# A change to a kernel

A Trainium2 kernel in Tile. Each change is traced through the code before it is run; then its result is given, and at the end why.

## The inputs

From the reference program:

~~~python
kernel_name = 'mk_seq_preln_d2_jaxref_r8_639f72'
~~~

The reference program's inputs, by name, type and shape:

~~~text
L0_attn_x: float32 [16, 512, 128]
L0_attn_W_in: float32 [512, 128]
L0_attn_conv_w: float32 [256, 1, 4]
L0_attn_conv_b: float32 [256]
L0_attn_A_log: float32 [256, 16]
L0_attn_D: float32 [256]
L0_attn_W_out: float32 [128, 256]
L0_ffn_Wp: float32 [128, 128]
L0_ffn_bp: float32 [128]
L0_ffn_We: float32 [8, 128, 128]
L0_ffn_be: float32 [8, 128]
L0_ffn_Vg: float32 [8, 128, 64]
L1_attn_W_DQ: float32 [128, 32]
L1_attn_W_UQ: float32 [32, 128]
L1_attn_W_QR: float32 [32, 64]
L1_attn_W_DKV: float32 [128, 32]
L1_attn_W_UK: float32 [32, 128]
L1_attn_W_UV: float32 [32, 128]
L1_attn_W_KR: float32 [128, 4]
L1_attn_W_O: float32 [128, 128]
L1_ffn_w1_w: float32 [512, 128]
L1_ffn_w1_s: float32 [512]
L1_ffn_w2_w: float32 [512, 128]
L1_ffn_w2_s: float32 [512]
L1_ffn_h1_w: float32 [512, 512]
L1_ffn_h1_s: float32 [512]
L1_ffn_h2_w: float32 [512, 512]
L1_ffn_h2_s: float32 [512]
L1_ffn_w3_w: float32 [128, 512]
L1_ffn_w3_s: float32 [128]
~~~

## The kernel

This version passes the check below. Parts that the changes do not touch are left out, as marked.

~~~python
import math
from contextlib import ExitStack
import concourse.bass as bass
import concourse.tile as tile
from concourse import mybir, bass_isa
from concourse.masks import make_identity
from concourse._compat import with_exitstack
F32 = mybir.dt.float32
F32R = mybir.dt.float32r
AF = mybir.ActivationFunctionType
ALU = mybir.AluOpType
AX = mybir.AxisListType
PSUM = bass.MemoryType.PSUM
P = 128
NB = 16
S = 512
NT = S // P
DM = 128
# ... lines 19 to 28 stand in the diff
        getattr(inst, "ins", inst), getattr(prev, "ins", prev).name,
        mybir.DependencyInfo(mybir.DependencyClass.NoSync, mybir.DependencyReason.DATA),
        reason="table order",
    )
@with_exitstack
def kernel_body(
    ctx: ExitStack,
    tc: tile.TileContext,
    x: bass.AP,
    w_in: bass.AP,
    conv_row: bass.AP,
    ssm_vec: bass.AP,
    w_out: bass.AP,
    vgt: bass.AP,
    wexp: bass.AP,
    bexp: bass.AP,
    w_lat: bass.AP,
    w_q: bass.AP,
    w_k: bass.AP,
    sel: bass.AP,
    w_uv: bass.AP,
    w_o: bass.AP,
    tab_k: bass.AP,
    tab_q: bass.AP,
    w12: bass.AP,
    h1: bass.AP,
    h2: bass.AP,
    w3: bass.AP,
    ffn_vec: bass.AP,
    out: bass.AP,
):
    nc = tc.nc
    xr = x.rearrange("(b t p) d -> b p t d", p=P, t=NT)
    outr = out.rearrange("(b t p) d -> b p t d", p=P, t=NT)
# ... lines 63 to 102 stand in the diff
        for t in range(NT):
            nc.vector.bn_stats(st[:, t, :], xt[:, t, :])
        for t in range(NT):
            nc.vector.bn_aggr(mv[:, t, :], st[:, t, :])
        ve = ln.tile([P, NT], F32, tag="ve", name=f"ve_{name}")
        nc.vector.tensor_scalar_add(ve, mv[:, :, 1], EPS)
        rstd = ln.tile([P, NT], F32, tag="rstd", name=f"rstd_{name}")
        nc.gpsimd.tensor_tensor(rstd, ve, mhalf, ALU.pow)
        xn = ln.tile([P, NT, DM], F32, tag="xn", name=f"xn_{name}")
        for t in range(NT):
            nc.vector.tensor_scalar(
                xn[:, t, :], xt[:, t, :], mv[:, t, 0:1], rstd[:, t : t + 1],
                ALU.subtract, ALU.mult,
            )
        ps = psum.tile([P, S], F32, tag="msc", name=f"lnT_{name}")
        for t in range(NT):
            nc.tensor.transpose(ps[:, t * P : (t + 1) * P], xn[:, t, :], ident)
        return ps
    rw = []
    wn = []
# ... lines 123 to 329 stand in the diff
        shape = list(src.shape)
        parts = [ffnw.tile(shape, F32R, tag=f"{name}{i}", name=f"{name}{i}") for i in range(2)]
        flat = [p.rearrange("p k c -> p (k c)") if len(shape) == 3 else p for p in parts]
        sf = src.rearrange("p k c -> p (k c)") if len(shape) == 3 else src
        for c in range(0, sf.shape[1], S):
            st = stage.tile([P, S], F32, tag="wst", name=f"{name}st{c}")
            nc.sync.dma_start(out=st, in_=sf[:, c : c + S])
            nc.gpsimd.tensor_copy(flat[0][:, c : c + S], st)
            nc.gpsimd.tensor_sub(flat[1][:, c : c + S], st, flat[0][:, c : c + S].bitcast(F32))
        return parts
    wst = ctx.enter_context(tc.tile_pool(name="wst", bufs=1))
    w12p = load_parts(w12, "w12", wst)
    h1p = load_parts(h1, "h1", wst)
    h2p = load_parts(h2, "h2", wst)
    w3p = load_parts(w3, "w3", wst)
    with ExitStack() as sc:
        work = sc.enter_context(tc.tile_pool(name="workC", bufs=2))
        esb = sc.enter_context(tc.tile_pool(name="esb", bufs=3))
        psum = sc.enter_context(tc.tile_pool(name="psC", bufs=1, space=PSUM))
        cmask2 = work.tile([P, 2, P], F32, tag="cmask2", name="cmask2", bufs=1)
        nc.gpsimd.memset(cmask2, 1.0)
        nc.gpsimd.affine_select(
            out=cmask2, in_=cmask2, pattern=[[0, 2], [1, P]], compare_op=ALU.is_ge,
            fill=0.0, base=0, channel_multiplier=-1,
        )
        vts = []
        for i in range(2):
            v = work.tile([P, NT, NH, 32], F32, tag=f"v{i}", name=f"v{i}", bufs=1)
            nc.gpsimd.memset(v, 0.0)
            nc.gpsimd.memset(v[:, :, :, DH : DH + 1], 1.0)
            vts.append(v)
        def project(b, got):
            ps = layernorm_t(xs[b], psum, f"c{b}")
            xT = work.tile([P, S], F32, tag="xT", name=f"xT{b}")
            nc.scalar.copy(xT, ps)
            yield
            pl = psum.tile([96, S], F32, tag="msc", name=f"pl{b}")
            nc.tensor.matmul(pl, wlat_sb, xT, start=True, stop=True)
            cc = work.tile([96, S], F32, tag="cc", name=f"cc{b}")
            nc.vector.tensor_mul(cc, pl, tabk_sb)
            yield
            pq = psum.tile([P, S], F32, tag="msc", name=f"pq{b}")
            nc.tensor.matmul(pq, wq_sb[64:96, 0:P], cc[64:96, :], start=True, stop=True)
            qr = work.tile([P, S], F32, tag="qr", name=f"qr{b}")
            nc.vector.tensor_mul(qr, pq, tabq_sb)
            yield
            v = vts[b % 2]
            pv = psum.tile([P, NT, NH, DH], F32, tag="msc", name=f"pv{b}")
            for t in range(NT):
                nc.tensor.matmul(
                    pv[:, t, :, :], cc[0:32, t * P : (t + 1) * P], wuv_sb,
                    start=True, stop=True,
                )
            nc.scalar.copy(
                v.rearrange("p t h d -> p (t h) d")[:, :, 0:DH],
                pv.rearrange("p t h d -> p (t h) d"),
            )
            yield
            qT = work.tile([P, 4, S], F32, tag="qT", name=f"qT{b}")
            kT = work.tile([P, 4, S], F32, tag="kT", name=f"kT{b}")
            got.extend([qT, kT, v])
            for g in range(4):
                pq = psum.tile([P, S], F32, tag="msc", name=f"pqg{b}_{g}")
                nc.tensor.matmul(
                    pq, wq_sb[64:96, (1 + g) * P : (2 + g) * P], cc[64:96, :],
                    start=True, stop=False,
                )
                nc.tensor.matmul(
                    pq, sel_sb[:, g * P : (g + 1) * P], qr, start=False, stop=True
                )
                nc.scalar.copy(qT[:, g, :], pq)
                yield
                pk = psum.tile([P, S], F32, tag="msc", name=f"pkg{b}_{g}")
                nc.tensor.matmul(
                    pk, wk_sb[:, g * P : (g + 1) * P], cc[0:40, :], start=True, stop=True
                )
                nc.vector.tensor_copy(kT[:, g, :], pk)
                yield
        OFF = [0, 512, 1024, 896]
        NCOL = 1280
        def scores(b, got, heads):
            qT, kT, _ = got
            pss = [
                psum.tile([P, 3 * S], F32, tag="sc", name=f"sc{b}_{h}", bufs=2) for h in heads
            ]
            for j in range(NT):
                for h, ps in zip(heads, pss):
                    g, r = h // 4, 32 * (h % 4)
                    nc.tensor.matmul(
                        ps[:, OFF[j] : OFF[j] + S - j * P],
                        kT[r : r + 32, g, j * P : (j + 1) * P],
                        qT[r : r + 32, g, j * P :],
                        start=True, stop=True, tile_position=(r, 0),
                    )
            es = []
            for h, ps in zip(heads, pss):
                e = esb.tile([P, NCOL], F32, tag="e", name=f"e{b}_{h}")
                nc.vector.tensor_scalar(e, ps[:, 0:NCOL], 80.0, -80.0, ALU.min, ALU.max)
                nc.scalar.activation(e, e, AF.Exp, scale=RSQ)
                for lo, step in ((0, S), (896, P)):
                    d = e[:, lo : lo + 2 * step].rearrange("p (a c) -> p a c", c=step)
                    nc.gpsimd.tensor_mul(d[:, :, 0:P], d[:, :, 0:P], cmask2)
                es.append(e)
            return es
        def values(av, got, heads, es):
            v = got[2]
            for j in range(NT):
                for h, e in zip(heads, es):
                    r = 32 * (h % 4)
                    nc.tensor.matmul(
                        av[r : r + 32, j * P :], v[:, j, h, :],
                        e[:, OFF[j] : OFF[j] + S - j * P],
                        start=(j == 0), stop=(j == NT - 1), tile_position=(0, r),
                    )
        def normalise(b, g, av, attn):
            oT = work.tile([P, S], F32, tag="oT", name=f"oT{b}_{g}")
            nc.scalar.copy(oT, av)
            pn = psum.tile([P, NT, 4, 32], F32, tag="msc", name=f"pn{b}_{g}")
            for t in range(NT):
                nc.tensor.transpose(pn[:, t, :, :], oT[:, t * P : (t + 1) * P], ident)
            rs = work.tile([P, NT, 4], F32, tag="rs", name=f"rs{b}_{g}")
            nc.vector.reciprocal(rs, pn[:, :, :, DH])
            nc.vector.tensor_mul(
                attn.rearrange("p t (h d) -> p t h d", d=DH)[:, :, 4 * g : 4 * g + 4, :],
                pn[:, :, :, 0:DH],
                rs.unsqueeze(3).to_broadcast([P, NT, 4, DH]),
            )
        def attend(b, got, nextp):
            attn = work.tile([P, NT, DM], F32, tag="attn", name=f"attn{b}")
            avs = {}
            last = None
            def finish(heads, es):
                g = heads[0] // 4
                if g not in avs:
                    avs[g] = psum.tile([P, S], F32, tag="av", name=f"av{b}_{g}")
                values(avs[g], got, heads, es)
                if heads[1] % 4 == 3:
                    normalise(b, g, avs[g], attn)
            for pr in range(NH // 2):
                heads = [2 * pr, 2 * pr + 1]
                es = scores(b, got, heads)
                if last is not None:
                    finish(*last)
                last = (heads, es)
                for _ in range(2):
                    next(nextp, None)
            finish(*last)
            for _ in nextp:
                pass
            pt = psum.tile([P, S], F32, tag="msc", name=f"pt{b}")
            for t in range(NT):
                nc.tensor.transpose(pt[:, t * P : (t + 1) * P], attn[:, t, :], ident)
            aT = work.tile([P, S], F32, tag="aT", name=f"aT{b}")
            nc.scalar.copy(aT, pt)
            po = psum.tile([P, NT, DM], F32, tag="msc", name=f"poc{b}")
            for t in range(NT):
                nc.tensor.matmul(
                    po[:, t, :], aT[:, t * P : (t + 1) * P], wo_sb, start=True, stop=True
                )
            nc.vector.tensor_add(xs[b], po, xs[b])
        got = []
        for _ in project(0, got):
            pass
        for b in range(NB):
            ngot = []
            nextp = project(b + 1, ngot) if b + 1 < NB else iter(())
            attend(b, got, nextp)
            got = ngot
    with ExitStack() as sd:
        work = sd.enter_context(tc.tile_pool(name="workD", bufs=2))
# ... lines 500 to 531 stand in the diff
                work.tile([P, 4, S], F32R, tag=f"hin{i}", name=f"hin{b}_{i}", bufs=3)
                for i in range(2)
# ... lines 534 to 551 stand in the diff
                work.tile([P, 4, S], F32R, tag=f"hin{i}", name=f"h{li}_{b}_{i}", bufs=3)
                for i in range(2)
# ... lines 554 to 573 stand in the diff
            for t in range(NT):
                nc.tensor.transpose(pt[:, t, :], oT[:, t * P : (t + 1) * P], ident)
            ot = work.tile([P, NT, DM], F32, tag="ot", name=f"ot{b}")
            nc.vector.tensor_add(ot, pt, xs[b])
            nc.sync.dma_start(out=outr[b], in_=ot)
        NPR = NB // 2
        xin, hin = {}, {}
        for b in (0, 1):
            xin[b] = stage_in(b)
        for b in (0, 1):
            hin[b] = stage_gate(b, xin[b])
        for p in range(NPR):
            bs = (2 * p, 2 * p + 1)
            nx = (2 * p + 2, 2 * p + 3) if p + 1 < NPR else ()
            for b in bs:
                hin[b] = stage_hid(b, 2, h1p, hin[b])
            for b in nx:
                xin[b] = stage_in(b)
            for b in bs:
                hin[b] = stage_hid(b, 3, h2p, hin[b])
            for b in nx:
                hin[b] = stage_gate(b, xin[b])
            for b in bs:
                stage_out(b, hin[b])
def _rope_tables():
    import numpy as np
    inv = (np.float32(10000.0) ** (-np.arange(0, 4, 2, dtype=np.float32) / np.float32(4))).astype(np.float32)
    ang = (np.arange(S, dtype=np.float32)[:, None] * inv).astype(np.float32).astype(np.float64)
    cos = np.repeat(np.cos(ang).T, 2, axis=0)
    sin = np.repeat(np.sin(ang).T, 2, axis=0)
    sin[0::2] = -sin[0::2]
    return cos.astype(np.float32), sin.astype(np.float32)
def _layout(i):
    import numpy as np
    f = np.float32
    swap = [1, 0, 3, 2]
    cos, sin = _rope_tables()
    a = {}
    a["x"] = i["L0_attn_x"].reshape(NB * S, DM)
    a["w_in"] = i["L0_attn_W_in"].T
    a["conv_row"] = i["L0_attn_conv_w"][:, 0, :].T.reshape(NK * 256)
    a["ssm_vec"] = np.concatenate(
        [
            i["L0_attn_conv_b"].reshape(2, P).T,
            i["L0_attn_D"].reshape(2, P).T,
            i["L0_attn_A_log"].reshape(2, P, NS).transpose(1, 0, 2).reshape(P, 2 * NS),
        ],
        axis=1,
    )
    a["w_out"] = i["L0_attn_W_out"].T.reshape(2, P, DM).transpose(1, 0, 2)
    a["vgt"] = i["L0_ffn_Vg"].transpose(2, 0, 1)
    a["wexp"] = np.concatenate(
        [i["L0_ffn_Wp"].T, i["L0_ffn_We"].transpose(2, 0, 1).reshape(DM, NE * DM)], axis=1
    )
    a["bexp"] = np.concatenate([i["L0_ffn_be"], i["L0_ffn_bp"][None]], axis=0)
    kr = i["L1_attn_W_KR"]
    lat = np.zeros((DM, 96), f)
    lat[:, 0:32] = i["L1_attn_W_DKV"]
# ... lines 632 to 634 left out
    a["w_lat"] = lat
# ... lines 636 to 644 left out
    sel = np.zeros((P, 4, 4, 32), f)
    for d in range(4):
        wk[32 + d, :, :, DH + d] = 1.0
        wk[36 + d, :, :, DH + d] = 1.0
        for h in range(NH):
            sel[4 * h + d, h // 4, h % 4, DH + d] = 1.0
            sel[64 + 4 * h + d, h // 4, h % 4, DH + d] = 1.0
    a["w_q"] = wq.reshape(32, 5 * P)
    a["w_k"] = wk.reshape(40, 4 * P)
    a["sel"] = sel.reshape(P, 4 * P)
    a["w_uv"] = i["L1_attn_W_UV"]
    a["w_o"] = i["L1_attn_W_O"]
# ... lines 657 to 661 left out
    a["tab_k"] = tk
    a["tab_q"] = np.concatenate([np.tile(cos, (NH, 1)), np.tile(sin, (NH, 1))], axis=0)
# ... lines 664 to 666 left out
    a["w3"] = i["L1_ffn_w3_w"].T.reshape(4, P, DM).transpose(1, 0, 2)
# ... lines 668 to 672 left out
def kernel(**inputs):
# ... lines 674 to 679 left out
    arrays, args = {}, []
    for name, a in _layout({k: _np.asarray(v) for k, v in inputs.items()}).items():
        arrays[f"in_{name}_dram"] = a
        args.append(nc.dram_tensor(f"in_{name}_dram", a.shape, _mybir.dt.from_np(a.dtype), kind="ExternalInput").ap())
    args.append(nc.dram_tensor("out_0_dram", (NB * S, DM), F32, kind="ExternalOutput").ap())
    with _tile.TileContext(nc) as tc:
        kernel_body(tc, *args)
    r = _run(nc, [arrays], core_ids=[0])
    return r.results[0]["out_0_dram"].reshape(NB, S, DM)
~~~

## The check

Each version is built for the chip and then run in the instruction-level simulator with its race detector on. The run must end, and the outputs must be finite and agree with the reference within bounds. A version can fail by a data race, a semaphore race, a deadlock, NaN or inf, wrong values, a read of memory that it has not written, or a refusal by the build. The simulator fills memory that was never written with NaN and refuses most reads of bytes that still belong to an earlier tile. Tile gives a tile its slot at its first write; tiles of one tag take their slots in the order in which the code first writes them, while other ready work may be reordered; a deadlock over slots is found when the kernel is built.

## Change 1, to the kernel above

~~~diff
--- before.py
+++ after.py
@@ -19,10 +19,14 @@
 NS = 16
 NK = 4
 NE = 8
-NG = 4
 NH = 16
 DH = 8
 EPS = 1e-5
+GROUPS = [list(range(0, 8)), list(range(8, 14)), [14, 15]]
+SUMS = (4, 4, 4, 4)
+NHT = 7
+S3AT = (2, 3, 4, 5, 7, 9, 11, 13, 15)
+S1AT = (14, 15, 20)
 RSQ = 1.0 / math.sqrt(12.0)
 def after(tc, inst, prev):
     tc.add_manual_dep(
@@ -63,40 +67,40 @@
     const = ctx.enter_context(tc.tile_pool(name="const", bufs=1))
     persist = ctx.enter_context(tc.tile_pool(name="persist", bufs=1))
     ln = ctx.enter_context(tc.tile_pool(name="ln", bufs=2))
+    dram = ctx.enter_context(tc.tile_pool(name="dram", bufs=1, space=bass.MemoryType.DRAM))
     def load(src, eng, name, shape=None, at=0, pool=const):
         t = pool.tile(list(shape or src.shape), F32, tag=name, name=name)
         n = src.shape[0]
         eng.dma_start(out=t[at : at + n], in_=src)
         return t
+    table = [None]
+    def act(*args, **kw):
+        i = nc.scalar.activation(*args, **kw)
+        if table[0] is not None:
+            after(tc, i, table[0])
+        table[0] = i
+        return i
+    def split(hi, lo, src):
+        nc.scalar.copy(hi, src)
+        nc.vector.tensor_sub(lo, src, hi.bitcast(F32))
+    PASSES = ((0, 0), (0, 1), (1, 0))
+    def products(pm, terms):
+        n = len(terms) * len(PASSES)
+        i = 0
+        for lp, rp in terms:
+            for a, c in PASSES:
+                nc.tensor.matmul(pm, lp[a], rp[c], start=(i == 0), stop=(i == n - 1))
+                i += 1
     xs = []
     for b in range(NB):
         xt = persist.tile([P, NT, DM], F32, tag=f"x{b}", name=f"x{b}")
         xs.append(xt)
     nc.sync.dma_start(out=xs[0], in_=xr[0])
-    win_sb = load(w_in, nc.sync, "win_sb")
-    cvw_sb = const.tile([P, NK, 256], F32, tag="cvw_sb", name="cvw_sb")
-    nc.gpsimd.dma_start(
-        out=cvw_sb.rearrange("p k c -> p (k c)"), in_=conv_row.partition_broadcast(P)
-    )
-    sv_sb = load(ssm_vec, nc.sync, "sv_sb")
-    wout_sb = load(w_out, nc.sync, "wout_sb")
-    vgt_sb = load(vgt, nc.sync, "vgt_sb")
-    for b in range(1, NB):
-        nc.sync.dma_start(out=xs[b], in_=xr[b])
+    nc.sync.dma_start(out=xs[1], in_=xr[1])
     ident = const.tile([P, P], F32, tag="ident", name="ident")
     make_identity(nc, ident)
     mhalf = const.tile([P, NT], F32, tag="mhalf", name="mhalf")
     nc.gpsimd.memset(mhalf, -0.5)
-    wexp_sb = load(wexp, nc.gpsimd, "wexp_sb")
-    bexp_sb = load(bexp, nc.gpsimd, "bexp_sb")
-    wlat_sb = load(w_lat, nc.gpsimd, "wlat_sb")
-    wq_sb = load(w_q, nc.gpsimd, "wq_sb", [96, w_q.shape[1]], at=64)
-    wk_sb = load(w_k, nc.gpsimd, "wk_sb")
-    sel_sb = load(sel, nc.gpsimd, "sel_sb")
-    wuv_sb = load(w_uv, nc.gpsimd, "wuv_sb")
-    wo_sb = load(w_o, nc.gpsimd, "wo_sb")
-    tabk_sb = load(tab_k, nc.gpsimd, "tabk_sb")
-    tabq_sb = load(tab_q, nc.gpsimd, "tabq_sb")
     def layernorm_t(xt, psum, name):
         st = ln.tile([P, NT, 6], F32, tag="st", name=f"st_{name}")
         mv = ln.tile([P, NT, 2], F32, tag="mv", name=f"mv_{name}")
@@ -123,207 +127,324 @@
     top1 = []
     waug = persist.tile([P, NB * NT, NE + 1], F32, tag="waug", name="waug")
     nc.gpsimd.memset(waug[:, :, NE : NE + 1], 1.0)
-    rmax = persist.tile([P, NB // NG], F32, tag="rmax", name="rmax")
-    ltri = const.tile([P, NE, NE], F32, tag="ltri", name="ltri")
-    nc.gpsimd.memset(ltri, 0.0)
-    for e in range(1, NE):
-        nc.gpsimd.memset(ltri[:, e, 0:e], 1.0)
-    with ExitStack() as xn2_scope:
-        xn2p = xn2_scope.enter_context(tc.tile_pool(name="xn2p", bufs=1))
-        xn2T = [None] * NB
-        gate = xn2_scope.enter_context(tc.tile_pool(name="gate", bufs=2))
-        with ExitStack() as sa:
-            wk1 = sa.enter_context(tc.tile_pool(name="wk1", bufs=1))
-            work = sa.enter_context(tc.tile_pool(name="work", bufs=2))
-            scan = sa.enter_context(tc.tile_pool(name="scan", bufs=4))
-            psum = sa.enter_context(tc.tile_pool(name="psA", bufs=2, space=PSUM))
-            wcv = wk1.tile([P, NK, 256], F32, tag="wcv", name="wcv")
+    rmax = persist.tile([P, len(GROUPS)], F32, tag="rmax", name="rmax")
+    xn2d = [
+        dram.tile([P, 2, S], F32, tag=f"xn2d{b}", name=f"xn2d{b}") for b in range(NB)
+    ]
+    with ExitStack() as sa:
+        wk1 = sa.enter_context(tc.tile_pool(name="wk1", bufs=1))
+        work = sa.enter_context(tc.tile_pool(name="work", bufs=2))
+        psum = sa.enter_context(tc.tile_pool(name="psA", bufs=2, space=PSUM))
+        mresp = [wk1.tile([P, NE, DM], F32R, tag=f"mres{i}", name=f"mres{i}") for i in range(2)]
+        wcvp = [wk1.tile([P, NK, 256], F32R, tag=f"wcv{i}", name=f"wcv{i}") for i in range(2)]
+        wrsp = [wk1.tile([P, 256], F32R, tag=f"wrs{i}", name=f"wrs{i}") for i in range(2)]
+        sv_sb = load(ssm_vec, nc.sync, "sv_sb", pool=wk1)
+        wout_sb = wk1.tile(list(w_out.shape), F32, tag="wout_sb", name="wout_sb")
+        na = wk1.tile([P, 2 * NS], F32, tag="na", name="na")
+        cb = sv_sb[:, 0:2]
+        dd = sv_sb[:, 2:4]
+        with ExitStack() as sp:
+            prep = sp.enter_context(tc.tile_pool(name="prep", bufs=1))
+            win_sb = load(w_in, nc.sync, "win_sb", pool=prep)
+            cvw_sb = prep.tile([P, NK, 256], F32, tag="cvw_sb", name="cvw_sb")
+            nc.gpsimd.dma_start(
+                out=cvw_sb.rearrange("p k c -> p (k c)"), in_=conv_row.partition_broadcast(P)
+            )
+            vgt_sb = load(vgt, nc.sync, "vgt_sb", pool=prep)
+            nc.sync.dma_start(out=wout_sb, in_=w_out)
             for k in range(NK):
-                nc.vector.tensor_mul(wcv[:, k, :], cvw_sb[:, k, :], win_sb[:, 0:256])
-            cb = sv_sb[:, 0:2]
-            dd = sv_sb[:, 2:4]
-            na = wk1.tile([P, 2 * NS], F32, tag="na", name="na")
-            nc.scalar.activation(na, sv_sb[:, 4 : 4 + 2 * NS], AF.Exp)
+                nc.vector.tensor_mul(cvw_sb[:, k, :], cvw_sb[:, k, :], win_sb[:, 0:256])
+            split(wcvp[0], wcvp[1], cvw_sb)
+            split(wrsp[0], wrsp[1], win_sb[:, 256:512])
+            act(na, sv_sb[:, 4 : 4 + 2 * NS], AF.Exp)
             nc.vector.tensor_scalar_mul(na, na, -1.0)
-            mres = wk1.tile([P, NE, DM], F32, tag="mres", name="mres")
+            mres = prep.tile([P, NE, DM], F32, tag="mres", name="mres")
             for e in range(NE):
-                pm = psum.tile([P, DM], F32, tag="msc", name=f"pm{e}")
+                pm = psum.tile([P, DM], F32, tag="mm", name=f"pm{e}", bufs=3)
                 nc.tensor.matmul(pm, vgt_sb[:, e, :], vgt_sb[:, e, :], start=True, stop=True)
                 nc.vector.tensor_sub(mres[:, e, :], ident, pm)
-            def stage1(b):
+            split(mresp[0], mresp[1], mres)
+        for b in range(2, NB):
+            nc.sync.dma_start(out=xs[b], in_=xr[b])
+        gate = sa.enter_context(tc.tile_pool(name="gate", bufs=1))
+        onec = wk1.tile([P, 2, 32], F32, tag="onec", name="onec")
+        nc.gpsimd.memset(onec, 0.0)
+        for r in range(2):
+            nc.gpsimd.memset(onec[:, r, r : r + 1], 1.0)
+        NAT, NBX = 4, 3
+        ats, bxs, xnps = [], [], []
+        for i in range(NAT):
+            a_ = wk1.tile([P, 2, S + 1], F32, tag=f"at{i}", name=f"at{i}")
+            nc.gpsimd.memset(a_[:, :, S : S + 1], 0.0)
+            ats.append(a_)
+        for i in range(NBX):
+            a_ = wk1.tile([P, 2, S + 1], F32, tag=f"bx{i}", name=f"bx{i}")
+            nc.gpsimd.memset(a_[:, :, S : S + 1], 0.0)
+            bxs.append(a_)
+        for i in range(2):
+            pair = [
+                wk1.tile([P, S + 4], F32R, tag=f"xnp{i}_{j}", name=f"xnp{i}_{j}") for j in range(2)
+            ]
+            for j in range(2):
+                nc.gpsimd.memset(pair[j][:, 0:4].bitcast(F32), 0.0)
+            xnps.append(pair)
+        count = {"at": 0, "bx": 0}
+        def stage1(p):
+            for i in range(2):
+                b = 2 * p + i
                 ps = layernorm_t(xs[b], psum, f"a{b}")
-                xnT = work.tile([P, S + NK - 1], F32, tag="xnT", name=f"xnT{b}")
-                nc.gpsimd.memset(xnT[:, 0 : NK - 1], 0.0)
-                nc.scalar.copy(xnT[:, NK - 1 :], ps)
-                xc = work.tile([P, 2, S], F32, tag="xc", name=f"xc{b}")
-                sres = work.tile([P, 2, S], F32, tag="sres", name=f"sres{b}")
+                xnp = xnps[i]
+                split(xnp[0][:, 4 : S + 4], xnp[1][:, 4 : S + 4], ps)
+                yield
+            xc = [work.tile([P, 2, S], F32, tag="xc", name=f"xc{p}_{h}", bufs=3) for h in range(2)]
+            sres = [work.tile([P, 2, S], F32, tag="sres", name=f"sres{p}_{h}", bufs=4) for h in range(2)]
+            for i in range(2):
+                xnp = xnps[i]
                 for h in range(2):
-                    pc = psum.tile([P, S], F32, tag="cv", name=f"pc{b}_{h}")
-                    for k in range(NK):
-                        nc.tensor.matmul(
-                            pc, wcv[:, k, h * P : (h + 1) * P], xnT[:, k : k + S],
-                            start=(k == 0), stop=(k == NK - 1),
-                        )
-                    nc.scalar.activation(xc[:, h, :], pc, AF.Silu, bias=cb[:, h : h + 1])
-                for h in range(2):
-                    pr = psum.tile([P, S], F32, tag="cv", name=f"pr{b}_{h}")
-                    nc.tensor.matmul(
-                        pr, win_sb[:, (2 + h) * P : (3 + h) * P], xnT[:, NK - 1 :],
-                        start=True, stop=True,
-                    )
-                    nc.scalar.activation(sres[:, h, :], pr, AF.Silu)
-                ex = work.tile([P, 2, S], F32, tag="ex", name=f"ex{b}")
-                nc.scalar.activation(ex, xc, AF.Exp, scale=-1.0)
-                nc.scalar.activation(ex, ex, AF.Ln, bias=1.0)
-                delta = ex
-                nc.gpsimd.tensor_add(delta, ex, xc)
-                bx = work.tile([P, 2, S], F32, tag="bx", name=f"bx{b}")
-                nc.gpsimd.tensor_mul(bx, xc, xc)
-                return xc, sres, delta, bx
-            def stage2(b, s1):
-                xc, sres, delta, bx = s1
-                for h in range(2):
-                    ys = psum.tile([P, S], F32, tag="ys", name=f"ys{b}_{h}")
-                    for n in range(NS):
-                        at = scan.tile([P, S], F32, tag="at", name=f"at{b}_{h}_{n}")
-                        nc.scalar.activation(
-                            at, delta[:, h, :], AF.Exp,
+                    pc = psum.tile([P, S], F32, tag="mm", name=f"pc{p}_{i}_{h}", bufs=3)
+                    products(pc, [
+                        ([w[:, k, h * P : (h + 1) * P] for w in wcvp],
+                         [x[:, k + 1 : k + 1 + S] for x in xnp])
+                        for k in range(NK)
+                    ])
+                    act(xc[h][:, i, :], pc, AF.Silu, bias=cb[:, h : h + 1])
+                    pr = psum.tile([P, S], F32, tag="mm", name=f"pr{p}_{i}_{h}", bufs=3)
+                    products(pr, [
+                        ([w[:, h * P : (h + 1) * P] for w in wrsp],
+                         [x[:, 4 : 4 + S] for x in xnp])
+                    ])
+                    act(sres[h][:, i, :], pr, AF.Silu)
+            delta, bx = [], []
+            for h in range(2):
+                d = work.tile([P, 2, S], F32, tag="delta", name=f"delta{p}_{h}", bufs=3)
+                act(d, xc[h], AF.Exp, scale=-1.0)
+                delta.append(d)
+            for h in range(2):
+                act(delta[h], delta[h], AF.Ln, bias=1.0)
+                nc.vector.tensor_add(delta[h], delta[h], xc[h])
+                q = bxs[count["bx"] % NBX]
+                count["bx"] += 1
+                nc.scalar.activation(q[:, :, 0:S], xc[h], AF.Square)
+                bx.append(q)
+            s1s[p] = (xc, sres, delta, bx)
+            yield
+        def stage2(p):
+            xc, sres, delta, bx = s1s[p]
+            for h in range(2):
+                ys = [
+                    psum.tile([P, S], F32, tag="ys", name=f"ys{p}_{h}_{i}", bufs=3)
+                    for i in range(2)
+                ]
+                hts = []
+                n = 0
+                for gi, g in enumerate(SUMS):
+                    hs = []
+                    for j in range(g):
+                        at = ats[count["at"] % NAT]
+                        count["at"] += 1
+                        act(
+                            at[:, :, 0:S], delta[h], AF.Exp,
                             scale=na[:, h * NS + n : h * NS + n + 1],
                         )
-                        ht = scan.tile([P, S], F32, tag="ht", name=f"ht{b}_{h}_{n}")
+                        ht = work.tile([P, 2 * (S + 1)], F32, tag="ht", name=f"ht{p}_{h}_{n}", bufs=NHT)
                         nc.vector.tensor_tensor_scan(
-                            ht, at, bx[:, h, :], 0.0, ALU.mult, ALU.add
+                            ht[:, 0 : 2 * S + 1],
+                            at.rearrange("p i s -> p (i s)")[:, 0 : 2 * S + 1],
+                            bx[h].rearrange("p i s -> p (i s)")[:, 0 : 2 * S + 1],
+                            0.0, ALU.mult, ALU.add,
                         )
-                        nc.tensor.matmul(ys, ident, ht, start=(n == 0), stop=(n == NS - 1))
+                        n += 1
+                        hs.append(ht)
+                        if j % 2 == 1:
+                            nc.gpsimd.dma_start(
+                                out=hs[j - 1][:, 0 : 2 * S + 1], in_=ht[:, 0 : 2 * S + 1],
+                                accum_op=ALU.add,
+                            )
+                        if j == 3:
+                            nc.gpsimd.dma_start(
+                                out=hs[0][:, 0 : 2 * S + 1], in_=hs[2][:, 0 : 2 * S + 1],
+                                accum_op=ALU.add,
+                            )
+                        if j == g - 1:
+                            for i in range(2):
+                                nc.tensor.matmul(
+                                    ys[i], ident, hs[0][:, i * (S + 1) : i * (S + 1) + S],
+                                    start=(gi == 0), stop=(gi == len(SUMS) - 1),
+                                )
                         yield
-                    nc.vector.tensor_mul(sres[:, h, :], ys, sres[:, h, :])
+                for i in range(2):
+                    nc.vector.tensor_mul(sres[h][:, i, :], ys[i], sres[h][:, i, :])
                     nc.vector.scalar_tensor_tensor(
-                        sres[:, h, :], sres[:, h, :], dd[:, h : h + 1], xc[:, h, :],
+                        sres[h][:, i, :], sres[h][:, i, :], dd[:, h : h + 1], xc[h][:, i, :],
                         ALU.add, ALU.mult,
                     )
-            n2 = [None]
-            def stage3(b, y):
+        n2 = [None]
+        first = {g[0]: gi for gi, g in enumerate(GROUPS)}
+        last = {g[-1]: gi for gi, g in enumerate(GROUPS)}
+        def stage3(p):
+            sres = s1s[p][1]
+            for i in range(2):
+                b = 2 * p + i
                 po = psum.tile([P, NT, DM], F32, tag="msc", name=f"po{b}")
                 for t in range(NT):
                     for h in range(2):
                         nc.tensor.matmul(
-                            po[:, t, :], y[:, h, t * P : (t + 1) * P], wout_sb[:, h, :],
+                            po[:, t, :], sres[h][:, i, t * P : (t + 1) * P], wout_sb[:, h, :],
                             start=(h == 0), stop=(h == 1),
                         )
                 nc.vector.tensor_add(xs[b], po, xs[b])
+                yield
                 ps = layernorm_t(xs[b], psum, f"b{b}")
-                xn2 = xn2p.tile([P, S], F32, tag=f"xn2_{b}", name=f"xn2_{b}")
-                nc.scalar.copy(xn2, ps)
-                xn2T[b] = xn2
-                if b % NG == 0:
-                    n2[0] = gate.tile([P, NG * NT, NE], F32, tag="n2", name=f"n2_{b}")
+                xn2 = work.tile([P, 2, S], F32R, tag="xn2", name=f"xn2_{b}")
+                split(xn2[:, 0, :], xn2[:, 1, :], ps)
+                nc.sync.dma_start(out=xn2d[b], in_=xn2.bitcast(F32))
+                yield
+                if b in first:
+                    n2[0] = gate.tile(
+                        [P, 8 * NT, NE], F32, tag="n2", name=f"n2_{b}"
+                    )
+                    n2g[first[b]] = n2[0]
+                pn = psum.tile([P, S], F32, tag="msc", name=f"pn{b}")
+                for r in range(2):
+                    sq = work.tile([P, 4, S], F32, tag="sq", name=f"sq{b}_{r}")
+                    for q in range(4):
+                        pg = psum.tile([P, S], F32, tag="mm", name=f"pg{b}_{r}_{q}", bufs=3)
+                        products(pg, [
+                            ([m[:, 4 * r + q, :] for m in mresp], [xn2[:, 0, :], xn2[:, 1, :]])
+                        ])
+                        nc.scalar.activation(sq[:, q, :], pg, AF.Square)
+                    yield
+                    for q in range(4):
+                        nc.tensor.matmul(
+                            pn[32 * q : 32 * q + 32, :], onec[:, r, :], sq[:, q, :],
+                            start=(r == 0), stop=(r == 1), tile_position=(0, 32 * q),
+                        )
+                nT = work.tile([P, S], F32, tag="nT", name=f"nT{b}", bufs=1)
+                nc.scalar.copy(nT, pn)
+                pt = psum.tile([P, NT, 4, 32], F32, tag="msc", name=f"pnt{b}")
                 for t in range(NT):
-                    pg = psum.tile([P, NE, DM], F32, tag="pg", name=f"pg{b}_{t}", bufs=1)
-                    for q in range(2):
-                        nc.tensor.matmul(
-                            pg[:, 4 * q : 4 * q + 4, :], xn2[:, t * P : (t + 1) * P],
-                            mres[:, 4 * q : 4 * q + 4, :], start=True, stop=True,
-                        )
-                    sq = work.tile([P, NE, DM], F32, tag="sq", name=f"sq{b}_{t}")
-                    nc.scalar.activation(sq, pg, AF.Square)
-                    nc.vector.tensor_reduce(
-                        n2[0][:, (b % NG) * NT + t, :], sq, AX.X, ALU.add
-                    )
-                if b % NG == NG - 1:
-                    route(b // NG, n2[0])
-            def route(g, nn):
-                G = NG * NT
-                sh3 = [P, G, NE]
-                nrm = gate.tile(sh3, F32, tag="nrm", name=f"nrm{g}")
-                nc.scalar.activation(nrm, nn, AF.Sqrt)
-                mn = gate.tile([P, G], F32, tag="mn", name=f"mn{g}")
-                nc.vector.tensor_reduce(mn, nrm, AX.X, ALU.min)
-                nc.vector.tensor_sub(nrm, nrm, mn.unsqueeze(2).to_broadcast(sh3))
-                nc.scalar.activation(nrm, nrm, AF.Exp, scale=-1.0)
-                sm = gate.tile([P, G], F32, tag="sm", name=f"sm{g}")
-                nc.vector.tensor_reduce(sm, nrm, AX.X, ALU.add)
-                nc.vector.reciprocal(sm, sm)
-                r = gate.tile(sh3, F32, tag="r", name=f"r{g}")
-                nc.vector.tensor_mul(r, nrm, sm.unsqueeze(2).to_broadcast(sh3))
-                nc.vector.tensor_reduce(rmax[:, g : g + 1], r, AX.XY, ALU.max)
-                sh4 = [P, G, NE, NE]
-                rj = r.unsqueeze(2).to_broadcast(sh4)
-                re = r.unsqueeze(3).to_broadcast(sh4)
-                eq = gate.tile(sh4, F32, tag="eq", name=f"eq{g}", bufs=1)
-                gt = gate.tile(sh4, F32, tag="gt", name=f"gt{g}", bufs=1)
-                nc.vector.tensor_tensor(eq, rj, re, ALU.is_equal)
-                nc.vector.tensor_tensor(gt, rj, re, ALU.is_gt)
-                nc.vector.tensor_mul(
-                    eq.rearrange("p g e j -> p g (e j)"),
-                    eq.rearrange("p g e j -> p g (e j)"),
-                    ltri.rearrange("p e j -> p (e j)").unsqueeze(1).to_broadcast([P, G, NE * NE]),
+                    nc.tensor.transpose(pt[:, t, :, :], nT[:, t * P : (t + 1) * P], ident)
+                gi = [k for k, g in enumerate(GROUPS) if b in g][0]
+                o = b - GROUPS[gi][0]
+                nc.vector.tensor_copy(
+                    n2[0][:, o * NT : (o + 1) * NT, :].rearrange("p t (r q) -> p t q r", r=2),
+                    pt[:, :, :, 0:2],
                 )
-                nc.vector.tensor_add(gt, gt, eq)
-                rank = gate.tile(sh3, F32, tag="rank", name=f"rank{g}")
-                nc.vector.tensor_reduce(rank, gt, AX.X, ALU.add)
-                w = persist.tile(sh3, F32, tag=f"w{g}", name=f"w{g}")
-                nc.vector.scalar_tensor_tensor(w, r, 1.0 / NE, r, ALU.is_gt, ALU.mult)
-                nc.vector.scalar_tensor_tensor(w, rank, 1.5, w, ALU.is_lt, ALU.mult)
-                sw = gate.tile([P, G], F32, tag="sw", name=f"sw{g}")
-                nc.vector.tensor_reduce(sw, w, AX.X, ALU.add)
-                nc.vector.scalar_tensor_tensor(sw, sw, 0.0, sw, ALU.is_equal, ALU.add)
-                nc.vector.reciprocal(sw, sw)
-                nc.vector.tensor_mul(w, w, sw.unsqueeze(2).to_broadcast(sh3))
-                t1 = persist.tile(sh3, F32, tag=f"t1_{g}", name=f"t1_{g}")
-                nc.vector.tensor_single_scalar(t1, rank, 0.5, ALU.is_lt)
-                wn.append(w)
-                top1.append(t1)
-            cur = stage1(0)
-            prev = None
-            for b in range(NB):
-                nxt = None
-                for i, _ in enumerate(stage2(b, cur)):
-                    if i == 2 and prev is not None:
-                        stage3(b - 1, prev)
-                    if i == 14 and b + 1 < NB:
-                        nxt = stage1(b + 1)
-                prev = cur[1]
-                cur = nxt
-            stage3(NB - 1, prev)
+                yield
+        n2g, s1s = {}, {}
+        def route(g):
+            nn = n2g[g]
+            G = len(GROUPS[g]) * NT
+            sh3 = [P, G, NE]
+            nrm = gate.tile([P, 8 * NT, NE], F32, tag="nrm", name=f"nrm{g}")[:, 0:G, :]
+            act(nrm, nn[:, 0:G, :], AF.Sqrt)
+            mn = gate.tile([P, G], F32, tag="mn", name=f"mn{g}")
+            nc.vector.tensor_reduce(mn, nrm, AX.X, ALU.min)
+            nc.vector.tensor_sub(nrm, nrm, mn.unsqueeze(2).to_broadcast(sh3))
+            act(nrm, nrm, AF.Exp, scale=-1.0)
+            sm = gate.tile([P, G], F32, tag="sm", name=f"sm{g}")
+            nc.vector.tensor_reduce(sm, nrm, AX.X, ALU.add)
+            nc.vector.reciprocal(sm, sm)
+            r = nrm
+            nc.vector.tensor_mul(r, nrm, sm.unsqueeze(2).to_broadcast(sh3))
+            nc.vector.tensor_reduce(rmax[:, g : g + 1], r, AX.XY, ALU.max)
+            rank = gate.tile([P, 8 * NT, NE], F32, tag="rank", name=f"rank{g}")[:, 0:G, :]
+            ge = gate.tile([P, 8 * NT, NE], F32, tag="ge", name=f"ge{g}")[:, 0:G, :]
+            for e in range(NE):
+                nc.vector.memset(rank[:, :, e : e + 1], float(NE - 1 - e))
+            for d in range(1, NE):
+                m = NE - d
+                nc.vector.tensor_tensor(
+                    ge[:, :, 0:m], r[:, :, 0:m], r[:, :, d:NE], ALU.is_ge
+                )
+                nc.vector.tensor_add(rank[:, :, d:NE], rank[:, :, d:NE], ge[:, :, 0:m])
+                nc.vector.tensor_sub(rank[:, :, 0:m], rank[:, :, 0:m], ge[:, :, 0:m])
+            w = waug[:, GROUPS[g][0] * NT : GROUPS[g][0] * NT + G, 0:NE]
+            nc.vector.scalar_tensor_tensor(w, r, 1.0 / NE, r, ALU.is_gt, ALU.mult)
+            nc.vector.scalar_tensor_tensor(w, rank, 1.5, w, ALU.is_lt, ALU.mult)
+            sw = gate.tile([P, G], F32, tag="sw", name=f"sw{g}")
+            nc.vector.tensor_reduce(sw, w, AX.X, ALU.add)
+            nc.vector.scalar_tensor_tensor(sw, sw, 0.0, sw, ALU.is_equal, ALU.add)
+            nc.vector.reciprocal(sw, sw)
+            nc.vector.tensor_mul(w, w, sw.unsqueeze(2).to_broadcast(sh3))
+            t1 = persist.tile(sh3, F32, tag=f"t1_{g}", name=f"t1_{g}")
+            nc.vector.tensor_single_scalar(t1, rank, 0.5, ALU.is_lt)
+            top1.append(t1)
+        NPR = NB // 2
+        for _ in stage1(0):
+            pass
+        for p in range(NPR):
+            s3 = stage3(p - 1) if p > 0 else iter(())
+            s1 = stage1(p + 1) if p + 1 < NPR else iter(())
+            for i, _ in enumerate(stage2(p)):
+                if i in S3AT:
+                    next(s3, None)
+                if i == S3AT[-1] and p > 0:
+                    for _ in s3:
+                        pass
+                    if 2 * p - 1 in last:
+                        route(last[2 * p - 1])
+                if i in S1AT:
+                    next(s1, None)
+        for _ in stage3(NPR - 1):
+            pass
+        route(len(GROUPS) - 1)
         gm = gate.tile([P, 1], F32, tag="gm", name="gm", bufs=1)
         nc.vector.tensor_reduce(gm, rmax, AX.X, ALU.max)
         gall = gate.tile([P, 1], F32, tag="gall", name="gall", bufs=1)
         nc.gpsimd.partition_all_reduce(gall, gm, P, bass_isa.ReduceOp.max)
         none = gate.tile([P, 1], F32, tag="none", name="none", bufs=1)
         nc.vector.tensor_single_scalar(none, gall, 1.0 / NE, ALU.is_le)
-        for g in range(NB // NG):
-            nc.vector.scalar_tensor_tensor(
-                waug[:, g * NG * NT : (g + 1) * NG * NT, 0:NE], top1[g], none, wn[g],
-                ALU.mult, ALU.add,
-            )
-        with ExitStack() as sb:
-            work = sb.enter_context(tc.tile_pool(name="workB", bufs=2))
-            psum = sb.enter_context(tc.tile_pool(name="psB", bufs=2, space=PSUM))
-            for b in range(NB):
-                pw = psum.tile([NE + 1, NT, P], F32, tag="msc", name=f"pw{b}")
-                for t in range(NT):
-                    nc.tensor.transpose(pw[:, t, :], waug[:, b * NT + t, :], ident)
-                wT = work.tile([NE + 1, NT, P], F32, tag="wT", name=f"wT{b}")
-                nc.scalar.copy(wT, pw)
-                for t in range(NT):
-                    lhs = xn2T[b][:, t * P : (t + 1) * P]
-                    pp = psum.tile([P, DM], F32, tag="pp", name=f"pp{b}_{t}")
-                    nc.tensor.matmul(pp, lhs, wexp_sb[:, 0:DM], start=True, stop=False)
-                    nc.tensor.matmul(pp, wT[:, t, :], bexp_sb, start=False, stop=True)
-                    pe = psum.tile([P, NE, DM], F32, tag="pe", name=f"pe{b}_{t}")
-                    for q in range(2):
-                        nc.tensor.matmul(
-                            pe[:, 4 * q : 4 * q + 4, :], lhs,
-                            wexp_sb[:, DM * (1 + 4 * q) : DM * (5 + 4 * q)],
-                            start=True, stop=True,
-                        )
-                    xt = xs[b][:, t, :]
-                    nc.vector.tensor_add(xt, pp, xt)
-                    for e in range(NE):
-                        nc.vector.scalar_tensor_tensor(
-                            xt, pe[:, e, :], waug[:, b * NT + t, e : e + 1], xt,
-                            ALU.mult, ALU.add,
-                        )
+        for g in range(len(GROUPS)):
+            o = GROUPS[g][0] * NT
+            w = waug[:, o : o + len(GROUPS[g]) * NT, 0:NE]
+            nc.vector.scalar_tensor_tensor(w, top1[g], none, w, ALU.mult, ALU.add)
+    cw = ctx.enter_context(tc.tile_pool(name="cw", bufs=1))
+    wexp_sb = load(wexp, nc.gpsimd, "wexp_sb", pool=cw)
+    bexp_sb = load(bexp, nc.gpsimd, "bexp_sb", pool=cw)
+    wlat_sb = load(w_lat, nc.gpsimd, "wlat_sb", pool=cw)
+    wq_sb = load(w_q, nc.gpsimd, "wq_sb", [96, w_q.shape[1]], at=64, pool=cw)
+    wk_sb = load(w_k, nc.gpsimd, "wk_sb", pool=cw)
+    sel_sb = load(sel, nc.gpsimd, "sel_sb", pool=cw)
+    wuv_sb = load(w_uv, nc.gpsimd, "wuv_sb", pool=cw)
+    wo_sb = load(w_o, nc.gpsimd, "wo_sb", pool=cw)
+    tabk_sb = load(tab_k, nc.gpsimd, "tabk_sb", pool=cw)
+    tabq_sb = load(tab_q, nc.gpsimd, "tabq_sb", pool=cw)
+    with ExitStack() as sb:
+        work = sb.enter_context(tc.tile_pool(name="workB", bufs=2))
+        psum = sb.enter_context(tc.tile_pool(name="psB", bufs=2, space=PSUM))
+        wexpp = [work.tile([P, 9 * DM], F32R, tag=f"wexp{i}", name=f"wexp{i}", bufs=1) for i in range(2)]
+        split(wexpp[0], wexpp[1], wexp_sb)
+        for b in range(NB):
+            xn2 = work.tile([P, 2, S], F32R, tag="xn2", name=f"xn2b_{b}")
+            nc.sync.dma_start(out=xn2.bitcast(F32), in_=xn2d[b])
+            pw = psum.tile([NE + 1, NT, P], F32, tag="msc", name=f"pw{b}")
+            for t in range(NT):
+                nc.tensor.transpose(pw[:, t, :], waug[:, b * NT + t, :], ident)
+            wT = work.tile([NE + 1, NT, P], F32, tag="wT", name=f"wT{b}")
+            nc.scalar.copy(wT, pw)
+            for t in range(NT):
+                lhs = [xn2[:, i, t * P : (t + 1) * P] for i in range(2)]
+                xt = xs[b][:, t, :]
+                for g in range(3):
+                    pe = psum.tile([P, 3, DM], F32, tag="pe", name=f"pe{b}_{t}_{g}", bufs=6)
+                    pf = pe.rearrange("p e d -> p (e d)")
+                    rhs = [w[:, 3 * DM * g : 3 * DM * (g + 1)] for w in wexpp]
+                    n = 0
+                    for a_, c_ in PASSES:
+                        nc.tensor.matmul(pf, lhs[a_], rhs[c_], start=(n == 0), stop=(n == 2 and g > 0))
+                        n += 1
+                    if g == 0:
+                        nc.tensor.matmul(pe[:, 0, :], wT[:, t, :], bexp_sb, start=False, stop=True)
+                    for j in range(3):
+                        e = 3 * g + j - 1
+                        if e < 0:
+                            nc.vector.tensor_add(xt, pe[:, 0, :], xt)
+                        else:
+                            nc.vector.scalar_tensor_tensor(
+                                xt, pe[:, j, :], waug[:, b * NT + t, e : e + 1], xt,
+                                ALU.mult, ALU.add,
+                            )
     ffnw = ctx.enter_context(tc.tile_pool(name="ffnw", bufs=1))
     fv_sb = load(ffn_vec, nc.sync, "fv_sb", pool=ffnw)
     def load_parts(src, name, stage):
@@ -500,32 +621,10 @@
         psum = sd.enter_context(tc.tile_pool(name="psD", bufs=1, space=PSUM))
         def vec(i, m):
             return fv_sb[:, 4 * i + m : 4 * i + m + 1]
-        PASSES = ((0, 0), (0, 1), (1, 0))
-        def products(pm, wparts, wat, xparts, xat):
-            n = len(xat) * len(PASSES)
-            i = 0
-            for wsel, xsel in zip(wat, xat):
-                for wp, xp in PASSES:
-                    nc.tensor.matmul(
-                        pm, wsel(wparts[wp]), xsel(xparts[xp]),
-                        start=(i == 0), stop=(i == n - 1),
-                    )
-                    i += 1
-        table = [None]
-        def act(*args, **kw):
-            i = nc.scalar.activation(*args, **kw)
-            chain(i)
-        def chain(i):
-            if table[0] is not None:
-                after(tc, i, table[0])
-            table[0] = i
-        def split(src, hi, lo):
-            nc.scalar.copy(hi, src)
-            nc.vector.tensor_sub(lo, src, hi.bitcast(F32))
         def stage_in(b):
             ps = layernorm_t(xs[b], psum, f"d{b}")
             xp = [work.tile([P, S], F32R, tag=f"xT{i}", name=f"xTd{b}_{i}") for i in range(2)]
-            split(ps, xp[0], xp[1])
+            split(xp[0], xp[1], ps)
             return xp
         def stage_gate(b, xp):
             hp = [
@@ -534,18 +633,13 @@
             ]
             for m in range(4):
                 p1 = psum.tile([P, S], F32, tag="mm", name=f"p1_{b}_{m}", bufs=6)
-                products(
-                    p1, w12p, [lambda w, m=m: w[:, m * P : (m + 1) * P]], xp, [lambda x: x]
-                )
+                products(p1, [([w[:, m * P : (m + 1) * P] for w in w12p], xp)])
                 p2 = psum.tile([P, S], F32, tag="mm", name=f"p2_{b}_{m}", bufs=6)
-                products(
-                    p2, w12p, [lambda w, m=m: w[:, 512 + m * P : 512 + (m + 1) * P]],
-                    xp, [lambda x: x],
-                )
+                products(p2, [([w[:, 512 + m * P : 512 + (m + 1) * P] for w in w12p], xp)])
                 sg = work.tile([P, S], F32, tag="sg", name=f"sg{b}_{m}")
                 act(sg, p1, AF.Silu, scale=vec(0, m))
                 nc.vector.scalar_tensor_tensor(sg, p2, vec(1, m), sg, ALU.mult, ALU.mult)
-                split(sg, hp[0][:, m, :], hp[1][:, m, :])
+                split(hp[0][:, m, :], hp[1][:, m, :], sg)
             return hp
         def stage_hid(b, li, wp, xp):
             hp = [
@@ -554,20 +648,19 @@
             ]
             for m in range(4):
                 pm = psum.tile([P, S], F32, tag="mm", name=f"pm{li}_{b}_{m}", bufs=6)
-                products(
-                    pm, wp, [lambda w, k=k, m=m: w[:, k, m * P : (m + 1) * P] for k in range(4)],
-                    xp, [lambda x, k=k: x[:, k, :] for k in range(4)],
-                )
+                products(pm, [
+                    ([w[:, k, m * P : (m + 1) * P] for w in wp], [x[:, k, :] for x in xp])
+                    for k in range(4)
+                ])
                 g = work.tile([P, S], F32, tag="g", name=f"g{li}_{b}_{m}")
                 act(g, pm, AF.Gelu, scale=vec(li, m))
-                split(g, hp[0][:, m, :], hp[1][:, m, :])
+                split(hp[0][:, m, :], hp[1][:, m, :], g)
             return hp
         def stage_out(b, xp):
             po = psum.tile([P, S], F32, tag="po", name=f"pod{b}")
-            products(
-                po, w3p, [lambda w, k=k: w[:, k, :] for k in range(4)],
-                xp, [lambda x, k=k: x[:, k, :] for k in range(4)],
-            )
+            products(po, [
+                ([w[:, k, :] for w in w3p], [x[:, k, :] for x in xp]) for k in range(4)
+            ])
             oT = work.tile([P, S], F32, tag="oT", name=f"oTd{b}", bufs=1)
             nc.scalar.activation(oT, po, AF.Copy, scale=fv_sb[:, 16:17])
             pt = psum.tile([P, NT, DM], F32, tag="msc", name=f"ptd{b}")
~~~

### Trace

1. Hunks in order.
- Constants: `NG` goes; `GROUPS`, `SUMS`, `NHT=7`, `S3AT` and `S1AT` arrive.
- Preamble: a DRAM pool; shared `act`, `split`, `products`; weight loads moved.
- Phase A: batches in pairs; F32R hi/lo parts; scans over 1025 columns; partial sums by accumulating DMA; norms by a ones matmul; a new `route`; xn2 stored in DRAM `xn2d`.
- Phase B: `cw` loads, xn2 reloaded, `pe` with 6 buffers.
- Phase D: the calls follow the new helper signatures.

2. Padded scan. `ats` and `bxs` are [P,2,513], and column 512 is memset to 0. `act` writes `at[:, :, 0:S]` and Square writes `q[:, :, 0:S]`, so that column stays 0. The scan covers flat 0..1024. At 512 the state is 0*state+0 = 0, so the second batch starts clean. The matmul reads 0..511 and 513..1024, all inside the written range. Column 1025 of `ht` is never read.

3. Partial sums, one group. j=1: hs[0]+=hs[1]. j=3: hs[2]+=hs[3], then hs[0]+=hs[2]. Then ys[0] and ys[1] read hs[0]. Could the second DMA overtake the first? The Trainium skill's DMA page says two DMAs on one queue are not ordered and that accumulates lose updates when they overlap. Both touch hs[0], and the second also reads hs[2], all tracked tile operands, so Tile puts completion waits between them. Issue is from gpsimd, the required engine for accumulation, with matching F32 dtypes. 1025 elements per partition also stays below 2048.

4. Slots of `ht`. A group needs 4 and there are 7. Tiles 4, 5, 6 take the remaining slots; tile 7 needs a release. Tile 1 is released after its DMA, which waits only on earlier scans. No cycle arises.

5. Generator timing. `stage2` yields 32 times, i=0..31. `stage3` yields 5 times per batch, 10 in all; 9 come from `S3AT` and i=15 drains the rest. `stage1` yields three times, at i=14, 15, 20, and the third sets `s1s[p+1]` before `stage2(p+1)`. On p=0 s3 is empty; on p=7 s1 is empty; `stage3(7)` runs after the loop.

6. Buffers across pairs. At i=20 of pair p, h=0 has finished in code order. `xc` (3) and `delta` (3) hold p/h1 plus two new tiles. `sres` (4) holds p and p+1, since `stage3(p-1)` ended at i=15. `bxs`: p=0 uses 0,1; p=1 uses 2,0; p=2 uses 1,2, each after its last scan. These persistent tiles get write-after-read edges from Tile.

7. Could the `act` chain close a cycle with PSUM slots? Each chain edge points back in code order, and slots of each tag are taken in code order. `pg` is emptied by an unchained Square. All edges point backwards in phase A, so none closes there.

8. PSUM. psA: mm 3 + ys 3 + msc 2 = 8 banks. psB: msc 2 + pe 6 = 8. `ys` needs two per h; the second one of h=1 reuses the bank released by h=0's multiply.

9. SBUF in phase A, bytes per partition.
- persist: 32768+2304+32+2048 = 37152. const: 544. ln: 2*2240 = 4480.
- wk1: 8192+8192+2048+160+1024+128+256+4*4128+3*4128+4*2080 = 57216.
- work: 12288+16384+12288+7*4128+8192+16384+2048 = 96480.
- prep: 2048+4096+4096+4096 = 14336; gate is smaller and comes later.
- Sum 210208 against about 208 KiB. It fits with about 2600 to spare. Phase B adds `cw` at about 17 KiB after `sa` is gone; C stays near 196 KiB.

10. Convolution. Data sits at 4..515 and pads 0..3 are zero. Tap k reads from k+1; k=3 starts at 4 and k=0 three earlier, as before. Split products are hi·hi + hi·lo + lo·hi; the lost term is lo·lo.

11. Norms. `pg` = mres_eᵀ·xn2; mres is symmetric, so squares sum over partitions. `onec[:, r, :]` places expert 4r+q on row 32q+r. Does one quadrant's start clear another's bits? By the PSUM page the clear covers only written quadrants, and each q owns one. r=0 starts, r=1 adds, and the other rows get zeros. After the transpose, `pt[:, :, :, 0:2]` is (q, r), and the destination view `(r q) -> q r` restores e=4r+q.

12. Route. Rank starts at 7-e; each pair with r_i>=r_j lowers i and raises j. For equal values the earlier expert ranks ahead, matching the removed `ltri`. Groups end at 7, 13, 15, routed at p=4, at p=7 and after the loop. `n2` with one buffer is rewritten at b=8 and b=14, each after its route. `rmax` has three columns, all written. `waug` columns 0..7 are written over 32+24+8 = 64 rows, and column 8 keeps its 1.0.

13. Phase B. Columns 0..127 are Wp, so e = 3g+j-1. For g=0 the first pass starts 384 columns and the bias adds to the first 128 with `start=False`. No matmul with `stop` writes columns 128..383; the PSUM page says `last_mm` has no observable effect on hardware. `bexp` has 9 rows, as does `wT`.

14. Is the DRAM round trip legal? Both sides are `bitcast(F32)`, so no cast occurs on the sync queue, and the bits were already split into F32R in phase A. The DRAM tile orders read after write. Whether a builder check objects to F32R operands whose last writer is typed F32 (also the pad memset) the Trainium skill does not say; nothing printed decides it.

15. Names. `wn` stays unused, and `n2g, s1s` are bound before any generator runs. `table` carries from phase A to D without harm. `vgt_sb`, `win_sb` and `cvw_sb` are last used inside `sp`. Each `split` call has hi, lo, src order.

16. Weighing. No fault was followed to a failure. The riskiest new access is the accumulating DMA into `hs[0]` followed by the matmul, closed by the tracked operands in `out=hs[0][:, 0 : 2 * S + 1]`. Residual doubts are the F32-typed writes to F32R tiles and the SBUF margin of about 2600 bytes. The forecast is a pass.

Verdict before the run: it passes the check (chance of passing: 77 in 100).

### Result

The version passed the check.

## Why change 1 passed

A near version deadlocked:

~~~text
DeadlockException: Deadlock detected!
Tile rank1_3884 (needed by I-3886, InstMemset from kernel.py::354) is waiting for a slot of tag 'rank' of pool 'gate' (bufs=1); all of that tag's slots are held by rank0_2410.
Tile sres1_1_428 (needed by I-551, InstActivation from kernel.py::78) is waiting for a slot of tag 'sres' of pool 'work' (bufs=3); all of that tag's slots are held by sres0_0_222, sres0_1_223, sres1_0_427.
Tile pc1_1_1_571 (needed by I-572, InstMatmult from kernel.py::92) is waiting for a slot of tag 'mm' of pool 'psA' (bufs=3); all of that tag's slots are held by pc1_1_0_552, pr1_0_1_547, pr1_1_0_566.
[cut]
~~~

From that version to this one:

~~~diff
--- before.py
+++ after.py
@@ -25,5 +25,5 @@
 GROUPS = [list(range(0, 8)), list(range(8, 14)), [14, 15]]
 SUMS = (4, 4, 4, 4)
-NHT = 8
+NHT = 7
 S3AT = (2, 3, 4, 5, 7, 9, 11, 13, 15)
 S1AT = (14, 15, 20)
@@ -191,6 +191,4 @@
         count = {"at": 0, "bx": 0}
         def stage1(p):
-            xc = [work.tile([P, 2, S], F32, tag="xc", name=f"xc{p}_{h}", bufs=3) for h in range(2)]
-            sres = [work.tile([P, 2, S], F32, tag="sres", name=f"sres{p}_{h}", bufs=3) for h in range(2)]
             for i in range(2):
                 b = 2 * p + i
@@ -199,4 +197,6 @@
                 split(xnp[0][:, 4 : S + 4], xnp[1][:, 4 : S + 4], ps)
                 yield
+            xc = [work.tile([P, 2, S], F32, tag="xc", name=f"xc{p}_{h}", bufs=3) for h in range(2)]
+            sres = [work.tile([P, 2, S], F32, tag="sres", name=f"sres{p}_{h}", bufs=4) for h in range(2)]
             for i in range(2):
                 xnp = xnps[i]
~~~

The easiest place to break is the lifetime of `sres`. `stage1(p + 1)` finishes at i=20 of `stage2(p)` and writes two new `sres` tiles. The two of pair p are still needed, because `stage3(p)` reads them only during `stage2(p+1)`. Four are live, and `tag="sres"` with `bufs=4` holds four.

The near version had `bufs=3`. Its message shows `sres1_1_428` waiting while `sres0_0_222`, `sres0_1_223` and `sres1_0_427` hold every slot. `pc1_1_1_571` waits behind `pr1_0_1_547`, whose reader `act(sres[h][:, i, :], pr, AF.Silu)` writes that tile. The rest of the loop is likely, since the message is cut: freeing `sres0_0` needs the batch 1 `po` matmuls, which follow batch 0's norm tiles in `msc`. Those need `pg` tiles, later in `mm` than `pc1_1_1`. The wait on `rank1_3884` is likely downstream.

The rule is from the section "The check": Tile gives a slot at the first write, in code order within a tag. So moving the `work.tile` calls below the first `yield` changes no slot order; what removes the wait is the fourth slot. `NHT = 7` pays for it: phase A totals 210208 of about 212800 bytes. An eighth `ht` of 4128 bytes would make 214336 (not run).

On a chip. No chip run of this version is shown, and a pass in the simulator leaves that open.

The trace in hindsight. The forecast was right. Steps 5 and 6 decided it: `sres` "(4) holds p and p+1, since `stage3(p-1)` ended at i=15", which is the count the near version lacked. Step 9's phase A sum recounts to 210208 with about 2600 spare. Its "C stays near 196 KiB" is off: about 196896 bytes, or 192 KiB, with some widths inferred from slices because their layout lines are left out. Step 7's "All edges point backwards" holds in phase A only because step 6 gives `sres` four slots; with three, a slot wait points forward to `stage3`. The result settles step 14's doubt for the builder and simulator in this kernel: its F32-typed writes into F32R tiles, the DMA from `xn2d` and the pad memset, are accepted. It also settles the SBUF margin.

To carry over. When a software pipeline starts the next stage before the last reader of the previous pair has run, count the live tiles of each tag at that point in code order, and compare with `bufs`, including PSUM tags whose readers write those tiles.
